# A change to a kernel

A Trainium2 kernel in Tile for eight cores. Each change is traced through the code before it is run; then its result is given, and at the end why.

## The inputs

From the reference program:

~~~python
kernel_name = 'mk_seq_preln_d1_jaxref_r8_197ccc'
~~~

The reference program's inputs, by name, type and shape, before any split over the cores:

~~~text
L0_attn_x: bfloat16 [4, 1024, 128]
L0_attn_Wq: bfloat16 [128, 512]
L0_attn_Wkv: bfloat16 [128, 1024]
L0_attn_Wout: bfloat16 [512, 128]
L0_attn_lambda_q1: bfloat16 [32]
L0_attn_lambda_k1: bfloat16 [32]
L0_attn_lambda_q2: bfloat16 [32]
L0_attn_lambda_k2: bfloat16 [32]
L0_attn_gamma: bfloat16 [64]
L0_ffn_sim_matrix: bfloat16 [128, 16]
L0_ffn_gates: bfloat16 [16]
L0_ffn_q_proj: bfloat16 [16, 128, 64]
L0_ffn_k_proj: bfloat16 [16, 128, 64]
L0_ffn_v_proj: bfloat16 [16, 128, 64]
L0_ffn_o_proj: bfloat16 [16, 64, 128]
~~~

## The kernel

This version passes the check below.

~~~python
import math
from collections import deque
from contextlib import ExitStack
import numpy as np
import concourse.bass as bass
import concourse.tile as tile
from concourse import mybir
from concourse.libnrt import (
    PhysicalAddress,
    get_dma_mask_from_physical,
    logical_to_physical_core_id,
)
F32 = mybir.dt.float32
BF = mybir.dt.bfloat16
AF = mybir.ActivationFunctionType
OP = mybir.AluOpType
LAMBDA_INIT = 0.8 - 0.6 * math.exp(-0.3 * 1)
NPASS = 4
NEG = -1e30
BIG = 1e30
def input_shard_spec():
    return {}
def _phys(arm, rank):
    first = arm.logical - arm.logical % 8
    return logical_to_physical_core_id(first + rank, arm.node_id_4, trn_type="TRN2")
def kernel(tc, ins, outs):
    nc = tc.nc
    out = outs[0]
    x = ins["L0_attn_x"]
    with ExitStack() as es:
        const = es.enter_context(tc.sbuf_pool(name="const", bufs=1))
        work = es.enter_context(tc.sbuf_pool(name="work", bufs=2))
        fwork = es.enter_context(tc.sbuf_pool(name="fwork", bufs=3))
        ppool = es.enter_context(tc.sbuf_pool(name="ppool", bufs=4))
        psS = es.enter_context(tc.psum_pool(name="psS", bufs=3))
        psA = es.enter_context(tc.psum_pool(name="psA", bufs=1))
        psM = es.enter_context(tc.psum_pool(name="psM", bufs=1))
        def sbank(shape, dt, name):
            return psS.tile(shape, dt, name=name, tag="S")
        def mbank(shape, dt, name):
            return psM.tile(shape, dt, name=name, tag="m")
        pid = nc.sync.partition_id()
        bidx = pid // 2
        par = pid % 2
        x5 = x.rearrange("b (i p two) c -> b two p i c", i=4, two=2, p=128)
        xq = const.tile([128, 4, 128], BF, name="xq")
        xo = const.tile([128, 4, 128], BF, name="xo")
        src = x5[bass.ds(bidx, 1), bass.ds(par, 1)].rearrange("b t p i c -> (b t p) i c")
        nc.sync.dma_start(out=xq[:], in_=src)
        src = x5[bass.ds(bidx, 1), bass.ds(1 - par, 1)].rearrange("b t p i c -> (b t p) i c")
        nc.sync.dma_start(out=xo[:], in_=src)
        wq = const.tile([128, 512], BF, name="wq")
        wkv = const.tile([128, 1024], BF, name="wkv")
        nc.scalar.dma_start(out=wq[:], in_=ins["L0_attn_Wq"][:, :])
        nc.scalar.dma_start(out=wkv[:], in_=ins["L0_attn_Wkv"][:, :])
        ptab = nc.inline_tensor(
            np.stack([np.full((128,), NEG, np.float32), np.zeros((128,), np.float32)]),
            name="ptab",
        )
        pb32 = const.tile([128, 128], F32, name="pb32")
        nc.sync.dma_start(
            out=pb32[:], in_=ptab[bass.ds(par, 1), :].rearrange("a c -> (a c)").partition_broadcast(128)
        )
        lamv = const.tile([128, 4, 32], BF, name="lamv")
        for i, n in enumerate(["q1", "k1", "q2", "k2"]):
            nc.sync.dma_start(
                out=lamv[:, i, :], in_=ins["L0_attn_lambda_" + n][:].partition_broadcast(128)
            )
        gcol = const.tile([128, 1], BF, name="gcol")
        for i in range(2):
            nc.sync.dma_start(
                out=gcol[64 * i : 64 * i + 64, :], in_=ins["L0_attn_gamma"][:].unsqueeze(1)
            )
        wout = const.tile([128, 4, 128], BF, name="wout")
        nc.sync.dma_start(
            out=wout[:], in_=ins["L0_attn_Wout"].rearrange("(a p) c -> p a c", p=128)
        )
        simt = const.tile([128, 16], BF, name="simt")
        nc.sync.dma_start(out=simt[:], in_=ins["L0_ffn_sim_matrix"][:, :])
        gat = const.tile([128, 16], BF, name="gat")
        nc.sync.dma_start(out=gat[:], in_=ins["L0_ffn_gates"][:].partition_broadcast(128))
        wqk2 = const.tile([128, 16, 2, 64], BF, name="wqk2")
        wv2 = const.tile([128, 16, 64], BF, name="wv2")
        wo2 = const.tile([128, 8, 128], BF, name="wo2")
        nc.sync.dma_start(out=wqk2[:, :, 0, :], in_=ins["L0_ffn_q_proj"].rearrange("e c d -> c e d"))
        nc.sync.dma_start(out=wqk2[:, :, 1, :], in_=ins["L0_ffn_k_proj"].rearrange("e c d -> c e d"))
        nc.sync.dma_start(out=wv2[:], in_=ins["L0_ffn_v_proj"].rearrange("e c d -> c e d"))
        nc.sync.dma_start(
            out=wo2[:],
            in_=ins["L0_ffn_o_proj"].rearrange("e d c -> (e d) c").rearrange("(j p) c -> p j c", p=128),
        )
        ident = const.tile([128, 128], BF, name="ident")
        epsc = const.tile([128, 2], F32, name="epsc")
        def act_pow(out, in_, expo, bias=0.0, scale=1.0):
            nc.scalar.activation(out, in_, AF.Ln, bias=bias, scale=scale)
            nc.scalar.activation(out, out, AF.Exp, scale=expo)
        ones = const.tile([128, 128], BF, name="ones")
        hmask = const.tile([128, 2], F32, name="hmask")
        V = const.tile([128, 8, 8, 65], BF, name="V")
        gath = [const.tile([128, 8, 128], BF, name=f"gath{p}") for p in range(NPASS)]
        kv = [const.tile([128, 256], BF, name=f"kv{p}") for p in range(NPASS)]
        kvr = [const.tile([128, 256], BF, name=f"kvr{p}") for p in range(NPASS)]
        trib = const.tile([128, 128], BF, name="trib")
        sel = const.tile([16, 16, 128], BF, name="sel")
        sel2 = const.tile([16, 8, 2, 64], BF, name="sel2")
        def early_consts():
            nc.vector.memset(ident[:], 0.0)
            nc.vector.memset(ones[:], 1.0)
            for g in range(4):
                nc.vector.memset(hmask[32 * g : 32 * g + 32, g % 2 : g % 2 + 1], 1.0)
                nc.vector.memset(hmask[32 * g : 32 * g + 32, 1 - g % 2 : 2 - g % 2], 0.0)
            nc.gpsimd.affine_select(
                out=ident[:], in_=ident[:], compare_op=OP.not_equal, fill=1.0, base=0,
                pattern=[[-1, 128]], channel_multiplier=1,
            )
            nc.scalar.preload_act_table_set("natural_log_exp_and_others")
            nc.vector.memset(epsc[:, 0:1], 1e-5)
            nc.vector.memset(epsc[:, 1:2], 1e-30)
            nc.gpsimd.memset(V[:, :, :, 64:65], 1.0)
        def late_consts():
            nc.gpsimd.memset(trib[:], 0.0)
            nc.gpsimd.affine_select(
                out=trib[:], in_=trib[:], compare_op=OP.is_ge, fill=NEG, base=0,
                pattern=[[1, 128]], channel_multiplier=-1,
            )
            nc.gpsimd.memset(sel[:], 0.0)
            nc.gpsimd.affine_select(
                out=sel[:], in_=sel[:], compare_op=OP.not_equal, fill=1.0, base=0,
                pattern=[[-1, 16], [0, 128]], channel_multiplier=1,
            )
            nc.gpsimd.memset(sel2[:], 0.0)
            nc.gpsimd.affine_select(
                out=sel2[:], in_=sel2[:], compare_op=OP.not_equal, fill=1.0, base=0,
                pattern=[[-2, 8], [-1, 2], [0, 64]], channel_multiplier=1,
            )
            for p in range(NPASS):
                nc.gpsimd.memset(kv[p][64:128, 128:256], 0.0)
        rwd = [nc.dram_tensor(f"rwd{p}", [16, 128], BF) for p in range(NPASS - 1)]
        hT = const.tile([128, 8, 128], BF, name="hT")
        tp8 = psA.tile([128, 8, 128], BF, name="tp8", tag="acc")
        def ln_stats(xt, st, mv, rstd, i0):
            for i in range(i0, i0 + 2):
                nc.vector.bn_stats(out=st[:, i, :], in_=xt[:, i, :])
            for i in range(i0, i0 + 2):
                nc.vector.bn_aggr(out=mv[:, i, :], in_=st[:, i, :])
            act_pow(rstd[:, i0 : i0 + 2], mv[:, i0 : i0 + 2, 1], -0.5, bias=epsc[:, 0:1])
        def ln_tiles(half):
            return [
                const.tile([128, 4, 6], F32, name=f"st{half}"),
                const.tile([128, 4, 2], F32, name=f"mv{half}"),
                const.tile([128, 4], F32, name=f"rstd{half}"),
            ]
        def ln_apply(xt, half, mv, rstd, h, i):
            nc.vector.tensor_scalar(
                h[:, i, :], xt[:, i, :], mv[:, i, 0:1], rstd[:, i : i + 1],
                op0=OP.subtract, op1=OP.mult,
            )
            nc.tensor.transpose(tp8[:, 4 * half + i, :], h[:, i, :], ident[:])
        def ht_evac(b0, n, eng):
            eng(hT[:, b0 : b0 + n, :], tp8[:, b0 : b0 + n, :])
        QT = [const.tile([128, 2, 4, 128], BF, name=f"QT{p}") for p in range(NPASS)]
        KT = [const.tile([128, 8, 128], BF, name=f"KT{c}") for c in range(4)]
        def proj_q(ps, p, c0):
            for c in range(c0, c0 + 2):
                nc.tensor.matmul(
                    ps[:, c - c0, :], wq[:, c * 128 : c * 128 + 128], hT[:, p, :],
                    start=True, stop=True, skip_group_check=True,
                )
        def proj_kx(ps, c, b0, n):
            nc.tensor.matmul(
                ps, wkv[:, c * 128 : c * 128 + 128],
                hT[:, b0 : b0 + n, :].rearrange("c b t -> c (b t)"), start=True, stop=True,
                skip_group_check=True,
            )
        def evac_kx(ps, c, b0, n):
            nc.vector.tensor_copy(KT[c][:, b0 : b0 + n, :].rearrange("p a t -> p (a t)"), ps)
        def proj_vx(ps, c, b0, n):
            for kk in range(n):
                nc.tensor.matmul(
                    ps[:, kk * 128 : kk * 128 + 128], hT[:, b0 + kk, :],
                    wkv[:, 512 + c * 128 : 512 + c * 128 + 128],
                    start=True, stop=True, skip_group_check=True,
                )
        def evac_vx(ps, c, b0, n):
            nc.vector.tensor_copy(
                V[:, b0 : b0 + n, 2 * c : 2 * c + 2, 0:64],
                ps.rearrange("p (k h d) -> p k h d", k=n, h=2),
            )
        accS = [const.tile([128, 8, 2, 65], F32, name=f"accS{i}") for i in range(2)]
        Ss = {}
        Ps = {}
        accs = [None]
        def qk(n, j):
            p, c = UNITS[n // 2]
            g = n % 2
            S = sbank([128, 2, 512], F32, "S")
            Ss[n, j] = S
            for kk in range(4):
                for b in range(2):
                    rows = slice(64 * b, 64 * b + 64)
                    nc.tensor.matmul(
                        S[:, b, kk * 128 : kk * 128 + 128], KT[c][rows, 4 * g + kk, :],
                        QT[p][rows, j, c, :], start=True, stop=True, skip_group_check=True,
                    )
        def ex(n, j):
            P = ppool.tile([128, 2, 4, 128], BF, name="P")
            Ps[n, j] = P
            S = Ss.pop((n, j))
            nc.scalar.activation(
                P[:].rearrange("p b m q -> p b (m q)"), S[:], AF.Exp, scale=32.0 ** -0.5
            )
        def pvmm(n, j):
            p, c = UNITS[n // 2]
            g = n % 2
            P = Ps.pop((n, j))
            if g == 0 and j == 0:
                t = psA.tile([128, 512], F32, name="acc", tag="acc")
                accs[0] = t[:, 0:260].rearrange("p (b j d) -> p b j d", b=2, j=2)
            for b in range(2):
                for kk in range(4):
                    nc.tensor.matmul(
                        accs[0][:, b, j, :], P[:, b, kk, :], V[:, 4 * g + kk, 2 * c + b, :],
                        start=(g == 0 and j == 0 and b == 0 and kk == 0),
                        stop=(g == 1 and kk == 3), skip_group_check=True,
                    )
        early_consts()
        for p in range(NPASS):
            nc.vector.memset(gath[p][:], 0.0)
        groups = [list(range(8))]
        cc = es.enter_context(
            tc.collective(
                replica_groups=groups,
                shared_outs=[t[:] for t in gath] + [t[:] for t in kvr],
                sems=2 * NPASS,
            )
        )
        def arms():
            return tc.SwitchCoreId([mybir.EngineType.Pool], n=256)
        def send(dst_ap, src_ap, arm, rank, sem):
            ph = _phys(arm, rank)
            pa = PhysicalAddress.from_phys(ph)
            mask = get_dma_mask_from_physical(arm.pa.phys, ph)
            cc.remote_dma(
                dst_ap, src_ap, remote_sem=sem, pid=pa.pnc, routing_id=arm.pa.rid,
                dma_engine_mask=mask,
            )
        def n_engines(arm, src_rank, dst_rank):
            return bin(get_dma_mask_from_physical(_phys(arm, src_rank), _phys(arm, dst_rank))).count("1")
        nlam = const.tile([128, 1], F32, name="nlam")
        woutg = const.tile([128, 4, 128], BF, name="woutg")
        simn = const.tile([128, 16], BF, name="simn")
        sig = const.tile([128, 16], F32, name="sig")
        parb = const.tile([128, 128], BF, name="parb")
        def derived():
            lprod = const.tile([128, 2, 32], F32, name="lprod")
            nc.vector.tensor_tensor(lprod[:, 0, :], lamv[:, 0, :], lamv[:, 1, :], OP.mult)
            nc.vector.tensor_tensor(lprod[:, 1, :], lamv[:, 2, :], lamv[:, 3, :], OP.mult)
            lsum = const.tile([128, 2], F32, name="lsum")
            nc.vector.tensor_reduce(lsum[:], lprod[:], mybir.AxisListType.X, OP.add)
            lexp = const.tile([128, 2], F32, name="lexp")
            yield -2
            nc.scalar.activation(lexp[:], lsum[:], AF.Exp)
            yield -3
            nc.vector.tensor_tensor(nlam[:], lexp[:, 1:2], lexp[:, 0:1], OP.subtract)
            nc.vector.tensor_scalar(nlam[:], nlam[:], -LAMBDA_INIT, None, op0=OP.add)
            gsc = const.tile([128, 1], F32, name="gsc")
            nc.vector.tensor_scalar(gsc[:], gcol[:], 1.0 - LAMBDA_INIT, None, op0=OP.mult)
            nc.vector.tensor_scalar(woutg[:], wout[:], gsc[:], None, op0=OP.mult)
            sgx = const.tile([128, 16], F32, name="sgx")
            nc.vector.tensor_scalar(sgx[:], gat[:], -1.0, 80.0, op0=OP.mult, op1=OP.min)
            yield -2
            nc.scalar.activation(sgx[:], sgx[:], AF.Exp)
            sqf = const.tile([128, 16], F32, name="sqf")
            nc.vector.tensor_tensor(sqf[:], simt[:], simt[:], OP.mult)
            sq = const.tile([128, 16], BF, name="sq")
            nc.vector.tensor_copy(sq[:], sqf[:])
            yield 2
            cps = mbank([128, 16], F32, "cps")
            nc.tensor.matmul(cps[:], ones[:], sq[:], start=True, stop=True)
            cn = const.tile([128, 16], F32, name="cn")
            nc.vector.tensor_scalar(cn[:], cps[:], 1e-24, None, op0=OP.max)
            nc.vector.tensor_scalar(sgx[:], sgx[:], 1.0, None, op0=OP.add)
            nc.vector.reciprocal(sig[:], sgx[:])
            yield -2
            act_pow(cn[:], cn[:], -0.5)
            yield -3
            nc.vector.tensor_tensor(simn[:], simt[:], cn[:], OP.mult)
            pd = const.tile([128, 128], F32, name="pd")
            nc.vector.tensor_tensor(pd[:], ident[:], pb32[:], OP.mult)
            nc.vector.tensor_tensor(parb[:], trib[:], pd[:], OP.add)
            yield 1
        def projq_gen(p):
            ps = mbank([128, 4, 128], F32, "pq")
            proj_q(ps[:, 0:2, :], p, 0)
            proj_q(ps[:, 2:4, :], p, 2)
            for j in range(2):
                nc.vector.tensor_scalar(
                    QT[p][:, j, :, :], ps[:], hmask[:, j : j + 1], None, op0=OP.mult
                )
            yield 2
        attn_n = [const.tile([128, 8, 64], BF, name=f"attn_n{i}") for i in range(2)]
        def norm(p, h0, G, tail):
            A = accS[p % 2]
            eng = nc.vector if tail else nc.gpsimd
            O1 = A[:, h0 : h0 + G, 0, 0:64]
            O2 = A[:, h0 : h0 + G, 1, 0:64]
            r = work.tile([128, G, 2], F32, name=f"r{G}")
            nc.vector.reciprocal(r[:], A[:, h0 : h0 + G, :, 64])
            nc.vector.tensor_scalar(r[:, :, 1], r[:, :, 1], nlam[:], None, op0=OP.mult)
            att = work.tile([128, G, 64], F32, name=f"att{G}")
            t2 = work.tile([128, G, 64], F32, name=f"t2{G}")
            eng.tensor_tensor(att[:], O1, r[:, :, 0:1].to_broadcast([128, G, 64]), OP.mult)
            eng.tensor_tensor(t2[:], O2, r[:, :, 1:2].to_broadcast([128, G, 64]), OP.mult)
            eng.tensor_tensor(att[:], att[:], t2[:], OP.add)
            eng.tensor_tensor(t2[:], att[:], att[:], OP.mult)
            yield -5
            ms = work.tile([128, G], F32, name=f"ms{G}")
            nc.vector.tensor_reduce(ms[:], t2[:], mybir.AxisListType.X, OP.add)
            yield -2
            act_pow(ms[:], ms[:], 0.5, bias=epsc[:, 1:2], scale=1.0 / 64.0)
            yield -2
            nc.vector.tensor_scalar(ms[:], ms[:], 1e-8, None, op0=OP.add)
            nc.vector.reciprocal(ms[:], ms[:])
            nc.vector.tensor_tensor(
                attn_n[p % 2][:, h0 : h0 + G, :], att[:],
                ms[:].unsqueeze(2).to_broadcast([128, G, 64]), OP.mult,
            )
            yield 1
        x1s = {}
        done, sent, stored, kvdone = [], [], [], []
        ov = out.rearrange("b (i p two) c -> i p b (two c)", i=4, two=2, p=128)
        def recv(arm, q):
            cc.wait_inc(
                cc.sems[NPASS + q], sum(n_engines(arm, r, 0) for r in range(1, 8)),
                acquire=[gath[q][:]],
            )
        def store(q):
            nc.sync.dma_start(
                out=ov[q], in_=gath[q][:].rearrange("p (b two) c -> p b (two c)", two=2)
            )
        def ffn(p, tail):
            def bank(shape, dt, name):
                return sbank(shape, dt, name) if tail else mbank(shape, dt, name)
            an = attn_n[p % 2][:].rearrange("p h d -> p (h d)")
            x1 = fwork.tile([128, 128], F32, name="x1")
            tp = bank([128, 4, 128], BF, "atp")
            for ch in range(4):
                nc.tensor.transpose(tp[:, ch, :], an[:, ch * 128 : ch * 128 + 128], ident[:])
            aT = fwork.tile([128, 4, 128], BF, name="aT")
            nc.vector.tensor_copy(aT[:], tp[:])
            yield 1
            op = bank([128, 128], F32, "op")
            for ch in range(4):
                nc.tensor.matmul(op[:], aT[:, ch, :], woutg[:, ch, :], start=(ch == 0), stop=(ch == 3))
            nc.vector.tensor_tensor(x1[:], op[:], xq[:, p, :], OP.add)
            st = fwork.tile([128, 6], F32, name="st2")
            nc.vector.bn_stats(out=st[:], in_=x1[:])
            mv = fwork.tile([128, 2], F32, name="mv2")
            nc.vector.bn_aggr(out=mv[:], in_=st[:])
            rs = fwork.tile([128, 2], F32, name="rs")
            if tail:
                act_pow(rs[:, 0:1], mv[:, 1:2], -0.5, bias=epsc[:, 0:1])
                rsq = fwork.tile([128, 1], F32, name="rsq")
                nc.vector.tensor_tensor(rsq[:], rs[:, 0:1], rs[:, 0:1], OP.mult)
                nc.vector.scalar_tensor_tensor(
                    rs[:, 1:2], mv[:, 1:2], 128.0, rsq[:], op0=OP.mult, op1=OP.mult
                )
                nc.vector.tensor_scalar(rs[:, 1:2], rs[:, 1:2], 1e-24, None, op0=OP.max)
                act_pow(rs[:, 1:2], rs[:, 1:2], -0.5)
            else:
                rcp = fwork.tile([128, 1], F32, name="rcp")
                nc.vector.tensor_scalar(rs[:, 0:1], mv[:, 1:2], 1e-5, None, op0=OP.add)
                nc.vector.reciprocal(rcp[:], rs[:, 0:1])
                nc.vector.scalar_tensor_tensor(
                    rs[:, 1:2], mv[:, 1:2], 128.0, rcp[:], op0=OP.mult, op1=OP.mult
                )
                nc.vector.tensor_scalar(rs[:, 1:2], rs[:, 1:2], 1e-24, None, op0=OP.max)
                yield -2
                act_pow(rs[:], rs[:], -0.5)
                yield -2
            h2 = fwork.tile([128, 128], BF, name="h2")
            nc.vector.tensor_scalar(
                h2[:], x1[:], mv[:, 0:1], rs[:, 0:1], op0=OP.subtract, op1=OP.mult
            )
            yield 1
            tp = bank([128, 128], BF, "h2t")
            nc.tensor.transpose(tp[:], h2[:], ident[:])
            h2T = fwork.tile([128, 128], BF, name="h2T")
            nc.vector.tensor_copy(h2T[:], tp[:])
            yield 1
            lg = bank([128, 16], F32, "lg")
            nc.tensor.matmul(lg[:], h2T[:], simn[:], start=True, stop=True)
            L = fwork.tile([128, 24], F32, name="L")
            nc.vector.memset(L[:, 16:24], NEG)
            nc.vector.scalar_tensor_tensor(
                L[:, 0:16], lg[:], rs[:, 1:2], sig[:], op0=OP.mult, op1=OP.subtract
            )
            mx = fwork.tile([128, 8], F32, name="mx")
            nc.vector.max(out=mx[:], in_=L[:, 0:16])
            ia = fwork.tile([128, 2], F32, name="ia")
            nc.vector.tensor_scalar(ia[:, 0:1], mx[:, 0:1], 0.0, None, op0=OP.is_le)
            nc.vector.tensor_scalar(ia[:, 1:2], mx[:, 0:1], 0.0, None, op0=OP.max)
            w = fwork.tile([128, 16], F32, name="w")
            nc.vector.tensor_scalar(
                w[:], L[:, 0:16], 0.0, ia[:, 1:2], op0=OP.max, op1=OP.subtract
            )
            tk = fwork.tile([128, 8], F32, name="tk")
            nc.vector.memset(tk[:, 2:8], NEG)
            nc.vector.tensor_copy(tk[:, 0:2], mx[:, 0:2])
            rp = fwork.tile([128, 24], F32, name="rp")
            nc.vector.match_replace(
                out=rp[:], in_to_replace=tk[:], in_values=L[:], imm_value=BIG
            )
            mk = fwork.tile([128, 16], F32, name="mk")
            nc.vector.tensor_scalar(
                mk[:], rp[:, 0:16], BIG, ia[:, 0:1], op0=OP.is_equal, op1=OP.mult
            )
            nc.vector.scalar_tensor_tensor(
                mk[:], L[:, 0:16], 0.0, mk[:], op0=OP.is_gt, op1=OP.max
            )
            yield -2
            nc.scalar.activation(w[:], w[:], AF.Exp)
            yield -2
            ws = fwork.tile([128, 1], F32, name="ws")
            nc.vector.scalar_tensor_tensor(
                w[:], w[:], 1.0, mk[:], op0=OP.mult, op1=OP.mult, accum_out=ws[:]
            )
            nc.vector.reciprocal(ws[:], ws[:])
            rw = fwork.tile([128, 16], BF, name="rw")
            nc.vector.tensor_scalar(rw[:], w[:], ws[:], None, op0=OP.mult)
            yield 1
            tr = bank([16, 128], BF, "tr")
            nc.tensor.transpose(tr[:], rw[:], ident[:])
            rwT = fwork.tile([16, 128], BF, name="rwT")
            nc.vector.tensor_copy(rwT[:], tr[:])
            yield 1
            hsT = fwork.tile([128, 16, 128], BF, name="hsT")
            rwb2 = fwork.tile([128, 8, 128], BF, name="rwb2")
            if tail:
                for e0 in range(0, 16, 4):
                    ps = bank([128, 4, 128], F32, "rwb")
                    for e in range(4):
                        nc.tensor.matmul(ps[:, e, :], sel[:, e0 + e, :], rwT[:], start=True, stop=True)
                    nc.vector.tensor_tensor(
                        hsT[:, e0 : e0 + 4, :], ps[:],
                        h2T[:].unsqueeze(1).to_broadcast([128, 4, 128]), OP.mult,
                    )
                for e0 in range(0, 8, 4):
                    ps = bank([128, 4, 128], F32, "rwb")
                    for e in range(4):
                        nc.tensor.matmul(
                            ps[:, e, :], sel2[:, e0 + e, :, :].rearrange("p a d -> p (a d)"), rwT[:],
                            start=True, stop=True,
                        )
                    nc.scalar.copy(rwb2[:, e0 : e0 + 4, :], ps[:])
            else:
                nc.sync.dma_start(out=rwd[p][:, :], in_=rwT[:])
                rwb = fwork.tile([128, 16, 128], BF, name="rwbS")
                nc.sync.dma_start(
                    out=rwb[:].rearrange("p e t -> p (e t)"),
                    in_=rwd[p][:, :].rearrange("e t -> (e t)").partition_broadcast(128),
                )
                rv = rwd[p][:, :].rearrange("(j two) t -> two j t", two=2)
                for k in range(2):
                    nc.sync.dma_start(
                        out=rwb2[64 * k : 64 * k + 64, :, :], in_=rv[k].partition_broadcast(64)
                    )
                yield -7
                for e0 in range(0, 16, 8):
                    nc.vector.tensor_tensor(
                        hsT[:, e0 : e0 + 8, :], rwb[:, e0 : e0 + 8, :],
                        h2T[:].unsqueeze(1).to_broadcast([128, 8, 128]), OP.mult,
                    )
                    yield (-1 if e0 == 0 else 1)
            kq = bank([128, 192], F32, "kq")
            for e in range(16):
                nc.tensor.matmul(
                    kq[:, 0:128], wqk2[:, e, :, :].rearrange("p a d -> p (a d)"), hsT[:, e, :],
                    start=(e == 0), stop=(e == 15), skip_group_check=True,
                )
            if not tail:
                yield 1
            for e in range(16):
                nc.tensor.matmul(
                    kq[:, 128:192], hsT[:, e, :], wv2[:, e, :],
                    start=(e == 0), stop=(e == 15), skip_group_check=True,
                )
            q2T = fwork.tile([128, 128], BF, name="q2T")
            nc.vector.tensor_copy(kv[p][0:64, 128:256], kq[64:128, 0:128])
            nc.vector.tensor_copy(
                kv[p][:, 0:128].rearrange("p (a d) -> p a d", a=2),
                kq[:, 128:192].unsqueeze(1).to_broadcast([128, 2, 64]),
            )
            nc.vector.tensor_copy(q2T[:], kq[:, 0:128])
            unsent = [q for q in done if q not in sent]
            for arm in arms():
                me = arm.logical % 8
                send(kvr[p][:], kv[p][:], arm, me ^ 1, cc.sems[p])
                if me != 0:
                    for q in unsent:
                        send(gath[q][:, me, :], gath[q][:, 0, :], arm, 0, cc.sems[NPASS + q])
                elif tail:
                    for q in sent:
                        recv(arm, q)
            if tail:
                for q in sent:
                    store(q)
                stored.extend(sent)
            sent.extend(unsent)
            yield -3
            cc.wait_inc(cc.sems[p], 16, acquire=[kvr[p][:]])
            kvdone.append(p)
            while any(q not in kvdone for q in range(p)):
                yield 1
            blocks = [(kv, p)] + [(s_, j) for j in range(p) for s_ in (kv, kvr)] + [(kvr, p)]
            nb_ = len(blocks)
            P2 = fwork.tile([128, 8, 128], BF, name="P2")
            S2t = {}
            CH = 4
            chunks = [blocks[i : i + CH] for i in range(0, nb_ - 1, CH)]
            if len(chunks[-1]) and chunks[-1][-1] == (kvr, p):
                chunks[-1] = chunks[-1][:-1]
            chunks.append([(kvr, p)])
            bi = 0
            for ch in chunks:
                if not ch:
                    continue
                S2 = bank([128, CH * 128], F32, "S2")
                for k, (s_, j) in enumerate(ch):
                    diag = j == p
                    nc.tensor.matmul(
                        S2[:, k * 128 : k * 128 + 128], s_[j][:, 128:256], q2T[:],
                        start=True, stop=True, skip_group_check=True,
                    )
                    if diag:
                        nc.tensor.matmul(
                            S2[:, k * 128 : k * 128 + 128], ident[:],
                            (trib if s_ is kv else parb)[:], start=False, stop=True,
                            skip_group_check=True,
                        )
                nc.scalar.activation(
                    P2[:, bi : bi + len(ch), :].rearrange("p a q -> p (a q)"),
                    S2[:, 0 : len(ch) * 128], AF.Exp, scale=0.125,
                )
                bi += len(ch)
                yield 1
            pv = bank([128, 130], F32, "pv")
            for bi, (s_, j) in enumerate(blocks):
                nc.tensor.matmul(
                    pv[:, 0:128], s_[j][:, 0:128], P2[:, bi, :],
                    start=(bi == 0), stop=(bi == nb_ - 1), skip_group_check=True,
                )
                nc.tensor.matmul(
                    pv[:, 128:129], P2[:, bi, :], ones[:, 0:1],
                    start=False, stop=(bi == nb_ - 1), skip_group_check=True,
                )
            rl = fwork.tile([128, 1], F32, name="rl")
            pvb = fwork.tile([128, 128], BF, name="pvb")
            nc.vector.tensor_copy(pvb[:], pv[:, 0:128])
            nc.vector.reciprocal(rl[:], pv[:, 128:129])
            mxT = fwork.tile([128, 8, 128], BF, name="mxT")
            for e0 in range(0, 8, 4):
                nc.vector.tensor_tensor(
                    mxT[:, e0 : e0 + 4, :], rwb2[:, e0 : e0 + 4, :],
                    pvb[:].unsqueeze(1).to_broadcast([128, 4, 128]), OP.mult,
                )
            yield 1
            o2 = bank([128, 128], F32, "o2")
            for j in range(8):
                nc.tensor.matmul(
                    o2[:], mxT[:, j, :], wo2[:, j, :], start=(j == 0), stop=(j == 7)
                )
            ob = gath[p][:, 0, :]
            nc.vector.scalar_tensor_tensor(ob, o2[:], rl[:], x1[:], op0=OP.mult, op1=OP.add)
            done.append(p)
            while tail and len(done) < NPASS:
                yield 1
            if tail:
                for arm in arms():
                    me = arm.logical % 8
                    for q in range(NPASS):
                        if me != 0 and q not in sent:
                            send(gath[q][:, me, :], gath[q][:, 0, :], arm, 0, cc.sems[NPASS + q])
                    for q in range(NPASS):
                        if me == 0 and q not in stored:
                            recv(arm, q)
                for q in range(NPASS):
                    if q not in stored:
                        store(q)
            yield 1
        bg = []
        def hook():
            used = False
            for g in list(bg):
                g[0] -= 1
                if g[0] <= 0 and not (used and g[2]):
                    try:
                        used = used or g[2]
                        lag = next(g[1])
                        g[0] = abs(lag)
                        g[2] = lag > 0
                    except StopIteration:
                        bg.remove(g)
        def add(g, psum=True, front=False):
            e = [0, g, psum]
            bg.insert(0, e) if front else bg.append(e)
            return e
        def kv_gens():
            yield from projq_gen(1)
            for c in range(1, 4):
                for g in range(2):
                    ps = mbank([128, 512], F32, "pk")
                    proj_kx(ps[:], c, 4 * g, 4)
                    evac_kx(ps[:], c, 4 * g, 4)
                    yield 1
                    ps = mbank([128, 512], F32, "pvv")
                    proj_vx(ps[:], c, 4 * g, 4)
                    evac_vx(ps[:], c, 4 * g, 4)
                    yield 1
        UNITS = [(0, 0), (1, 0), (0, 1), (1, 1), (0, 2), (0, 3), (1, 2), (1, 3)]
        UNITS += [(2, c) for c in range(4)] + [(3, c) for c in range(4)]
        E = mybir.EngineType
        LASTT = {1: (0, 4), 2: (4, 2), 3: (6, 2)}
        LAST = {1: (0, 4), 3: (4, 4)}
        with tc.manual_schedule(engines={E.PE, E.Activation, E.DVE, E.Pool}):
            st0, mv0, rstd0 = ln_tiles(0)
            st1, mv1, rstd1 = ln_tiles(1)
            h0 = const.tile([128, 4, 128], BF, name="h0")
            h1 = const.tile([128, 4, 128], BF, name="h1")
            ln_stats(xq, st0, mv0, rstd0, 0)
            ln_stats(xq, st0, mv0, rstd0, 2)
            ln_apply(xq, 0, mv0, rstd0, h0, 0)
            ln_apply(xq, 0, mv0, rstd0, h0, 1)
            ht_evac(0, 2, nc.scalar.copy)
            ln_stats(xo, st1, mv1, rstd1, 0)
            ln_apply(xq, 0, mv0, rstd0, h0, 2)
            ln_apply(xq, 0, mv0, rstd0, h0, 3)
            ht_evac(2, 2, nc.scalar.copy)
            qps = sbank([128, 2, 512], F32, "qps")
            kps = sbank([128, 2, 512], F32, "kps")
            proj_q(qps[:, 0, 0:256].rearrange("p (c t) -> p c t", c=2), 0, 0)
            proj_q(qps[:, 0, 256:512].rearrange("p (c t) -> p c t", c=2), 0, 2)
            proj_kx(kps[:, 0, 0:256], 0, 0, 2)
            proj_kx(kps[:, 0, 256:512], 0, 2, 2)
            proj_vx(qps[:, 1, :], 0, 0, 4)
            def qevac(j, c0, n):
                nc.scalar.activation(
                    QT[0][:, j, c0 : c0 + n, :].rearrange("p c t -> p (c t)"),
                    qps[:, 0, c0 * 128 : (c0 + n) * 128], AF.Identity, scale=hmask[:, j : j + 1],
                )
            qevac(0, 0, 1)
            qevac(1, 0, 1)
            evac_kx(kps[:, 0, :], 0, 0, 4)
            qk(0, 0)
            ln_stats(xo, st1, mv1, rstd1, 2)
            qevac(0, 1, 3)
            qevac(1, 1, 3)
            ln_apply(xo, 1, mv1, rstd1, h1, 0)
            ln_apply(xo, 1, mv1, rstd1, h1, 1)
            ht_evac(4, 2, nc.vector.tensor_copy)
            ln_apply(xo, 1, mv1, rstd1, h1, 2)
            ln_apply(xo, 1, mv1, rstd1, h1, 3)
            ht_evac(6, 2, nc.vector.tensor_copy)
            ex(0, 0)
            proj_kx(kps[:, 1, 0:256], 0, 4, 2)
            proj_kx(kps[:, 1, 256:512], 0, 6, 2)
            evac_kx(kps[:, 1, :], 0, 4, 4)
            qk(0, 1)
            evac_vx(qps[:, 1, :], 0, 0, 4)
            vps = mbank([128, 512], F32, "vps")[:]
            proj_vx(vps, 0, 4, 4)
            evac_vx(vps, 0, 4, 4)
            late_consts()
            add(kv_gens())
            add(derived(), False)
            NR = 8 * NPASS
            norms = {p: [] for p in range(NPASS)}
            def chain(p, c, others):
                yield from norm(p, *LAST[c], False)
                while any(o in bg for o in others):
                    yield -1
                yield from ffn(p, False)
            def evac_acc(n):
                p, c = UNITS[n // 2]
                if n % 2 == 0:
                    return
                nc.vector.tensor_copy(accS[p % 2][:, 2 * c : 2 * c + 2, :, :], accs[0])
                if p == NPASS - 1:
                    if c in LASTT:
                        for _ in norm(p, *LASTT[c], True):
                            pass
                elif c == 3:
                    add(chain(p, c, norms[p]), False)
                elif c in LAST:
                    norms[p].append(add(norm(p, *LAST[c], False), False, True))
            for n in range(NR):
                p, c = UNITS[n // 2]
                g = n % 2
                if n > 0:
                    ex(n, 0)
                ex(n, 1)
                if n + 1 < NR:
                    qk(n + 1, 0)
                    qk(n + 1, 1)
                if c == 0 and g == 0 and p in (2 - 1, 2):
                    add(projq_gen(p + 1), True, True)
                if g == 1:
                    hook()
                    pvmm(n - 1, 1)
                    pvmm(n, 0)
                    hook()
                else:
                    if n > 0:
                        pvmm(n - 1, 1)
                        evac_acc(n - 1)
                    hook()
                    pvmm(n, 0)
                    hook()
            pvmm(NR - 1, 1)
            evac_acc(NR - 1)
        bg.append([0, ffn(NPASS - 1, True), True])
        while bg:
            for g in list(bg) + bg[:-1]:
                try:
                    next(g[1])
                except StopIteration:
                    if g in bg:
                        bg.remove(g)
~~~

## The check

Each version is built for the chip and then run in the instruction-level simulator with its race detector on. The run must end, and the outputs must be finite and agree with the reference within bounds. A version can fail by a data race, a semaphore race, a deadlock, NaN or inf, wrong values, a read of memory that it has not written, or a refusal by the build. The simulator fills memory that was never written with NaN and refuses most reads of bytes that still belong to an earlier tile. Tile gives a tile its slot at its first write; tiles of one tag take their slots in the order in which the code first writes them, while other ready work may be reordered; a deadlock over slots is found when the kernel is built. The race detector takes semaphore waits and drains, with what follows from them, as order. Queue order serves between TensorE's matmuls and transposes, except in the row-tile case below; on another engine it does not order a compute instruction's write after an earlier compute instruction's read, whatever the distance. It also counts as data races, when nothing orders them, two engines on one PSUM bank and 32-partition quadrant, reads included; two matmuls from different row tiles of one tiling mode into one bank and quadrant; and two Pool instructions in which different Q7 cores both read or both write the same 16 partitions, the cores being counted from each operand's start partition. A wait on an engine's compute instruction covers its earlier compute instructions. Most reads of SBUF or PSUM bytes last written under another tensor's name are refused, padding included.

## Change 1, to the kernel above

~~~diff
--- before.py
+++ after.py
@@ -33,12 +33,11 @@
         fwork = es.enter_context(tc.sbuf_pool(name="fwork", bufs=3))
         ppool = es.enter_context(tc.sbuf_pool(name="ppool", bufs=4))
         psS = es.enter_context(tc.psum_pool(name="psS", bufs=3))
-        psA = es.enter_context(tc.psum_pool(name="psA", bufs=1))
-        psM = es.enter_context(tc.psum_pool(name="psM", bufs=1))
+        psA = es.enter_context(tc.psum_pool(name="psA", bufs=2))
         def sbank(shape, dt, name):
             return psS.tile(shape, dt, name=name, tag="S")
         def mbank(shape, dt, name):
-            return psM.tile(shape, dt, name=name, tag="m")
+            return psA.tile(shape, dt, name=name, tag="acc")
         pid = nc.sync.partition_id()
         bidx = pid // 2
         par = pid % 2
@@ -297,7 +296,7 @@
                 nc.vector.tensor_scalar(
                     QT[p][:, j, :, :], ps[:], hmask[:, j : j + 1], None, op0=OP.mult
                 )
-            yield 2
+            yield 1
         attn_n = [const.tile([128, 8, 64], BF, name=f"attn_n{i}") for i in range(2)]
         def norm(p, h0, G, tail):
             A = accS[p % 2]
@@ -708,14 +707,12 @@
                     hook()
                     pvmm(n - 1, 1)
                     pvmm(n, 0)
-                    hook()
                 else:
                     if n > 0:
                         pvmm(n - 1, 1)
                         evac_acc(n - 1)
-                    hook()
                     pvmm(n, 0)
-                    hook()
+                hook()
             pvmm(NR - 1, 1)
             evac_acc(NR - 1)
         bg.append([0, ffn(NPASS - 1, True), True])
~~~

### Trace

1. Hunks.
 - Pools: `psM` goes and `psA` has `bufs=2`. `mbank` now returns tag `"acc"`, shared with `tp8` and the attention accumulator.
 - `projq_gen` ends with `yield 1`, not 2.
 - Unit loop: an even `n` keeps one `hook()`, after `pvmm(n, 0)`; an odd `n` keeps two. A pair of trips has 3 hooks instead of 4, 48 in all instead of 64.

2. Space. `S` is `[128, 2, 512]` F32, two banks times three; `acc` is one bank times two. The total is 8 of 8 banks. `tp8` is 8·128·2 = 2048 bytes, so one bank. Closed.

3. Do three `acc` tiles ever have to be live in the fixed-order section? In the prologue `tp8` and `vps` take the two slots, and both are evacuated before `pvmm(0, 0)`. Later, `evac_acc(n - 1)` precedes the next accumulator's first write, so one accumulator is live and one slot remains for `mbank`. Only `kq` lives across a yield (`if not tail: yield 1`); its place is settled in step 7.

4. Are K, V and Q written before they are read? Even `n` holds hook 1.5n+1; odd `n` holds 1.5n+0.5 and 1.5n+1.5. H1 runs `projq_gen(1)`, before `qk(2)` at n=1. kv steps 2 and 3 run at H2 and H3. At n=2, `add(projq_gen(p + 1), True, True)` goes in front: it takes H4, and its `StopIteration` takes H5, since `used = used or g[2]` precedes `next`. kv step 4 therefore runs at H6, and step k at H(k+2).
 - `KT[1]` upper half: H6; `qk(5)` is issued at n=4, before H7. Tight, but held.
 - `V` c=1 upper: H7; `pvmm(5, 0)` follows H8.
 - `KT[2]`: H8, H10; `qk(8)` follows H10, `qk(9)` H12.
 - `KT[3]`: H12, H14; `qk(10)` follows H13, `qk(11)` H15.
 - `V` c=3: H13, H15; `pvmm(10, 0)` follows H15, `pvmm(11, 0)` H17.
 - `projq_gen(3)` runs at H25, before `qk(24)` at n=23.
 Every read follows its write.

5. Does `derived` arrive in time? H1, H3, H6 (`nlam`), H8; its PSUM step is blocked until kv ends at H16. `cps` is at H17, `act_pow` at H19, `simn` and `parb` at H22. The first `norm` is at H10, and `ffn(0)` starts at H29. Closed.

6. `work` has two slots, and `att4` lives over nine hooks. Can three norms overlap in fixed order? Norm(0, c=1): H10, H15, H17, H19. Norm(1, c=1): H13 to H22. Chain 0 starts at H19, where norm 0 ends. Norm 0 was inserted in front and chain 0 appended, so norm 0's last read is traced first and its slot is free. Later spans are H25–H34, H31–H40 and H37–H46; the synchronous norm(3, c=1) at n=28, before H43, meets only chain 2's. No third holder. `attn_n[1]` is rewritten there after `ffn(1)` transposed it at H37; `attn_n[0]` is rewritten from H40, after H29.

7. FFN positions. Chain 0: atp H29, op H30, h2t H35, lg H36; norm 2's stop takes H41, so tr is H42 and the DMA step H43, due again at H50. Chain 1: atp H37, op H38, h2t H44, lg H45, exp H47. Chain 2: atp H47, op H48. No `kq` is traced inside the 48 hooks, which closes step 3.

8. Tail, outside `manual_schedule`. `kq` of chain 0 is split around chain 2's `h2t`, but the last accumulator is gone, so two slots serve. Chain 1's `kq` is split around chain 0's `pv`; again two. `x1` has three slots and now four users: `ffn(3)` must wait for chain 0's last read. Chain 0 needs its own work, its partner's `kv[0]`, traced earlier, and the `acc` tiles of chains 1 and 2 that the code first writes before chain 0's, none of which needs `ffn(3)`'s `x1`; other ready work may pass the waiting write. No cycle.

9. PSUM flags in shared slots. `start=(g == 0 and j == 0 and b == 0 and kk == 0)` clears the whole bank on all quadrants, as the Trainium skill's PSUM page states for the first matmul's flag; the other accumulator regions then overwrite. Each tile owns its bank, so an `mbank` start cannot clear an open accumulator.

10. Exchange. Chain 2 traces the sends of q=0, 1 before `ffn(3)` receives them; q=2, 3 fall to the final loop through `sent` and `stored`. Each send and receive occurs once, and `kvdone` orders the kv waits.

11. Nothing found fails. The riskiest reads are `qk(5)` on `KT[1]`, closed by H6 before n=4, and the third `att4`, closed by list order at H19. The remaining doubt is slot handling in the tail. The forecast is a pass.

Verdict before the run: it passes the check (chance of passing: 83 in 100).

### Result

The version passed the check.

## Why change 1 passed

A near version read memory that it had not written, or went out of bounds:

~~~text
concourse.bass_interp.WorkerFailure: Worker process crashed during simulation: 1 (exit code 1), 2 (exit code 1), 3 (exit code 1), 4 (exit code 1), 5 (exit code 1), 6 (exit code 1), 7 (exit code 1), 8 (exit code 1)
Worker 1 raised RuntimeError: Attempt to read data for sbuf tensor KT1_172 (id: 45) accessed memory that's uninitialized
(The other workers' errors are in this exception's `raised`, and on stderr.)
~~~

From that version to this one:

~~~diff
--- before.py
+++ after.py
@@ -297,5 +297,5 @@
                     QT[p][:, j, :, :], ps[:], hmask[:, j : j + 1], None, op0=OP.mult
                 )
-            yield 2
+            yield 1
         attn_n = [const.tile([128, 8, 64], BF, name=f"attn_n{i}") for i in range(2)]
         def norm(p, h0, G, tail):
~~~

Among the pieces written after the changed `yield`, the tightest is the upper half of `KT[1]`. `qk(5, ...)` reads `KT[c][rows, 4 * g + kk, :]` with c=1, g=1, and is issued at n=4, after the sixth `hook()` and before the seventh. The change leaves only three hooks per pair of trips, so `kv_gens` has little slack.

With `yield 1`, `projq_gen(1)` runs at hook 1, and the two lower-half steps for c=1 at hooks 2 and 3. `projq_gen(2)`, added in front at n=2, takes hook 4. Its `StopIteration` takes hook 5, because `used = used or g[2]` comes before `next`. The upper-half `evac_kx` then runs at hook 6, one hook before it would be late.

With `yield 2`, the lower `KT[1]` half moves to hook 3 and the lower `V` half to hook 5. The front generator skips hook 5 and its stop takes hook 6. The upper half is written at hook 7, after `qk(5, ...)` in program order. That fits the near version's message about `KT1_172`, which names the tensor; the lower half, written at hook 3, precedes `qk(4, ...)`, so by this count the half is the upper one.

The rule comes from the code, where Python order fixes which instruction is traced first, and from the message: a matmul such as `qk(5, ...)` may not read never-written SBUF.

The trace in hindsight. The forecast was right. Step 4 decided it: it placed the upper half of `KT[1]` at H6 against `qk(5)` before H7, and saw that the front generator's stop also takes a hook. Recounted, no hook number is false. One phrase of step 8 needs a limit: `kv[0]` is traced before chain 0's last read of `x1`, but after `ffn(3)` first writes `x1` in the tail's second round, so that work too must pass the waiting write.

Step 4 does not list `V` for c=2; its writes fall at hooks 9 and 11, before `pvmm(8, 0)` and `pvmm(9, 0)`, so it holds too. Step 8 rested on the checker's rule that other ready work may be reordered past a write waiting for its slot. The pass settles that doubt for the build and the simulator: the fourth `x1` and the tail's shared `acc` slots do not deadlock. It settles nothing about the chip.

To carry over. When a change removes hooks or alters a generator's yields in a hand-scheduled loop, recount the hook at which each piece is written, including hooks spent on a generator's `StopIteration`, and compare it with the first trip that reads that piece.
